# A change to a kernel

A Trainium2 kernel in raw Bass. Each change is traced through the code before it is run; then its result is given, and at the end why.

## The inputs

From the reference program:

~~~python
kernel_name = 'mk_gnn_preln_d2_gnn_r8_f19c20'
~~~

The reference program's inputs, by name, type and shape:

~~~text
x: float32 [6250, 128]
src: int32 [206250]
dst: int32 [206250]
edge_attr_64: float32 [206250, 64]
L0_gnn_W1: float32 [128, 128]
L0_gnn_b1: float32 [128]
L0_gnn_W2: float32 [128, 128]
L0_gnn_b2: float32 [128]
L1_gnn_u: float32 [64, 64]
L1_gnn_w1: float32 [256, 256]
L1_gnn_b1: float32 [256]
L1_gnn_w2: float32 [256, 256]
L1_gnn_b2: float32 [256]
L1_gnn_w3: float32 [256, 128]
L1_gnn_b3: float32 [128]
~~~

## The kernel

This version passes the check below. Parts that the changes do not touch are left out, as marked.

~~~python
import itertools
from contextlib import ExitStack
import concourse.bass as bass
from concourse import mybir
ALU = mybir.AluOpType
ACT = mybir.ActivationFunctionType
AX = mybir.AxisListType
F32 = mybir.dt.float32
F16 = mybir.dt.float16
I32 = mybir.dt.int32
I16 = mybir.dt.int16
P = 128
N, F = 6250, 128
E = 206250
HI = -(-N // P)
NP = HI * P
# ... lines 17 to 29 left out
NB = NG // BG
BN = BG * GN
# ... lines 32 to 52 left out
EF = 64
HOT = AQ * AC * AW + EF - AW
# ... lines 55 to 70 left out
AROUNDS = -(-NP // AW)
assert RP * RT * SR == E and RP <= P
assert OVER % AC == 0 and 0 < OVER < AE and TURNS * AQ * AU == AT and AU % AS == 0
def build(nc, x, src, dst, attr, W1, b1, W2, b2, u, w1, c1, w2, c2, w3, c3, out):
    with ExitStack() as top:
        def sb(name, shape, dt, ctx=top):
            return ctx.enter_context(nc.sbuf_tensor(name, shape, dt))
        def ps(name, shape, ctx):
            return ctx.enter_context(nc.psum_tensor(name, shape, F32))
        def sem(name, ctx=top):
            return ctx.enter_context(nc.semaphore(name))
        def scratch(name, shape, dt):
            return nc.dram_tensor(name, shape, dt, kind="Internal").ap()
# ... lines 84 to 90 stand in the diff
        pstart = sb("pstart", [TP, FETCHES], F32)
        pcode = sb("pcode", [TP, FETCHES], F32)
# ... lines 93 to 99 left out
        W1_sb = sb("W1_sb", [P, F], F32)
        agg = sb("agg", [2 * EF, NP + AW], F32)
# ... lines 102 to 127 left out
        def inverse_root(ch, y, root, d, t):
            ch.link(nc.vector.reciprocal(y, root))
            ch.link(nc.vector.tensor_tensor(t, y, y, ALU.mult))
            ch.link(nc.vector.tensor_tensor(t, t, d, ALU.mult))
            ch.link(nc.vector.tensor_scalar(t, t, -0.5, 1.5, ALU.mult, ALU.add))
            ch.link(nc.vector.tensor_tensor(y, y, t, ALU.mult))
# ... lines 134 to 153 left out
        TB = 4
        BATCH = [(k, min(TB, HI - k)) for k in range(0, HI, TB)]
# ... lines 156 to 167 left out
        g_all = sb("g_all", [P, HI, 2, F], F16)
        g_hi, g_lo = g_all[:, :, 0, :], g_all[:, :, 1, :]
        operand_ctx = top.enter_context(ExitStack())
        scaled = sb("scaled", [P, 2, GB, F], F32, operand_ctx)
        gap = sb("gap", [P, 6 * F], F32, operand_ctx)
        h = sb("h", [P, HI, F], F32, operand_ctx)
        with ExitStack() as ph:
# ... lines 175 to 200 left out
            most_i = sb("most_i", [1, 1], I32, ph)
            rnd = sb("rnd", [1, 1], F32, ph)
# ... lines 203 to 210 stand in the diff
            turn_n = sb("turn_n", [TP, FETCHES, PN], F32, ph)
            ones_p = sb("ones_p", [P, 1], F32, ph)
            norm = sb("norm", [P, 1], F32, ph)
            bound = sb("bound", [P, 1], F32, ph)
            arows = sb("arows", [P, AU, AQ, AC, EF], F32, ph)
# ... lines 216 to 225 left out
            next_p = small_p[:, 0, 0:HI]
            mx_p = small_p[0:1, 0, 64:64 + HI]
# ... lines 228 to 238 stand in the diff
            s_const = sem("s_const", ph)
            s_codes = sem("s_codes", ph)
# ... lines 241 to 266 left out
            s_shift = sem("s_shift", ph)
            s_w = sem("s_w1", ph)
# ... lines 269 to 280 left out
            s_norm_p = sem("s_norm_p", ph)
            s_norm = sem("s_norm", ph)
# ... lines 283 to 297 left out
            def _(sp):
# ... lines 299 to 347 left out
                sp.wait_ge(s_w, 32)
            @block.gpsimd
            def _(pool):
# ... lines 351 to 389 left out
                nc.gpsimd.tensor_scalar(sdis[:, :], dis[:, :], SC1, 0.0, ALU.mult, ALU.add).then_inc(s_sdis, 1)
# ... lines 391 to 409 left out
            def _(dve):
# ... lines 411 to 419 left out
                def add_unit(r, i, k):
# ... lines 421 to 425 left out
                    for q in range(AQ):
                        dve.wait_ge(s_moved, n * AQ + (q + AS * AQ))
                        nc.vector.tensor_tensor(agg[:, bass.ds(at[q], AW)], agg[:, bass.ds(at[q], AW)],
                                                agg_p[:, k % AS, q * EF:q * EF + AW], ALU.add).then_inc(s_moved, 1)
# ... lines 430 to 435 left out
                nc.vector.tensor_scalar(ident[:, :], rel[:, :], 0.0, None, ALU.is_equal).then_inc(s_iota, 1)
# ... lines 437 to 455 left out
                nc.vector.tensor_scalar(tgt[:, :], tgt[:, :], -0.5, None, ALU.add).then_inc(s_halfway, 1)
# ... lines 457 to 469 left out
                for n in range(UNITS_A):
# ... lines 471 to 481 left out
                    elif m == 7:
# ... lines 483 to 486 left out
                        nc.vector.tensor_scalar(var[:, :], mean_var[:, :, 1], EPS, None, ALU.add).then_inc(s_var, 1)
                        dve.wait_ge(s_w, 32)
                        nc.vector.tensor_tensor(square[:, :], W1_sb[:, :], W1_sb[:, :], ALU.mult).then_inc(s_square, 1)
                        nc.vector.memset(ones_p[:, :], 1.0).then_inc(s_square, 1)
                    elif m == 10:
                        dve.wait_ge(s_root, 1)
                        inverse_root(ch, rstd[:, :], root[:, :], var[:, :], tmp[:, :])
                        nc.vector.scalar_tensor_tensor(out=shift[:, :], in0=mean_var[:, :, 0], scalar=-1.0,
                                                       in1=rstd[:, :], op0=ALU.mult, op1=ALU.mult).then_inc(s_shift, 1)
# ... lines 496 to 518 left out
                    elif m == 11:
                        dve.wait_ge(s_recounted, HI)
                        ch.link(nc.vector.tensor_scalar(cnt2[:, :], sign2[:, :], 0.5, SR / 2.0, ALU.mult, ALU.add))
                        nc.vector.scalar_tensor_tensor(out=cnt[:, 0:HI], in0=cnt[:, 0:HI], scalar=float(SR),
                                                       in1=cnt2[:, :], op0=ALU.mult, op1=ALU.add).then_inc(s_first, 1)
                    elif m == 13:
# ... lines 525 to 528 left out
                        nc.vector.tensor_scalar(deg[:, :], deg[:, :], 1.0, 1.0, ALU.add, ALU.max).then_inc(s_var, 1)
# ... lines 530 to 554 left out
                    elif m == 12:
                        dve.wait_ge(s_norm, 1)
# ... lines 557 to 569 left out
                with dve.If(rounds > 1):
                    with dve.Fori(1, rounds) as r:
                        nc.vector.tensor_scalar(iota_w[:, :], iota_w[:, :], float(AW), None, ALU.add).then_inc(s_turn, 1)
# ... lines 573 to 584 left out
            def _(act):
# ... lines 586 to 602 left out
                act.dma_start(W1_sb[:, :], W1).then_inc(s_w, 16)
                with nc.allow_non_contiguous_dma(reason="a bias, one element per partition"):
                    act.dma_start(b1_sb[:, :], b1.rearrange("(p a) -> p a", a=1)).then_inc(s_w, 16)
                for f, (t, c, n) in enumerate(AFILL):
                    act.wait_ge(s_aturned, f + 1)
                    nc.scalar.copy(relT[:, t:AT:2, c:c + n].rearrange("p q c -> p c q"),
# ... lines 609 to 611 left out
                nc.scalar.copy(hist[:, :], hist_p[:, :]).then_inc(s_hist, 1)
                act.wait_ge(s_hist_p, 2)
                nc.scalar.copy(tiles[:, :], tiles_p[:, :]).then_inc(s_hist, 1)
# ... lines 615 to 622 left out
                nc.scalar.activation(root[:, :], var[:, :], ACT.Sqrt).then_inc(s_root, 1)
                act.wait_ge(s_norm_p, 1)
                nc.scalar.activation(norm[:, :], norm_p[:, :], ACT.Sqrt).then_inc(s_norm, 1)
                act.wait_ge(s_shift, 1)
                for i, (k, n) in enumerate(BATCH):
                    for c in range(k, k + n):
# ... lines 629 to 639 stand in the diff
                    if i == 2:
                        act.wait_ge(s_pads, 2)
# ... lines 642 to 649 left out
                def scale(q):
# ... lines 651 to 653 left out
                    for c in range(n):
                        ins = nc.scalar.activation(scaled[:, q % 2, c, :], h[:, k + c, :], ACT.Identity,
                                                   scale=sdis[:, k + c:k + c + 1])
                    ins.then_inc(s_scaled, 1)
                    act.wait_ge(s_scaled, q + 1)
                    nc.scalar.copy(g_hi[:, k:k + n, :], scaled[:, q % 2, 0:n, :]).then_inc(s_hi, 1)
                act.wait_ge(s_stored, 48)
                act.wait_ge(s_sdis, 1)
# ... lines 662 to 668 stand in the diff
                def sum_unit(r, i, k):
                    n = (r * TURNS + i) * AU + k
# ... lines 671 to 673 left out
                    for q in range(AQ):
                        for c in range(AC):
                            e = (q * AC + c) * AW
                            t = c % 2 * EF
                            ins = nc.tensor.matmul(agg_p[t:t + EF, k % AS, q * EF:(q + 1) * EF], arows[:, k, q, c, :],
                                                   hot[:, k % AS, e:e + EF], start=(c < 2), stop=(c >= AC - 2))
                    ins.then_inc(s_summed, 1)
                pe.wait_ge(s_iota, 4)
                for f, (t, c, n) in enumerate(AFILL):
# ... lines 683 to 685 left out
                    for k in range(n):
                        ins = nc.tensor.transpose(tp[:, f % 2, k * AH:(k + 1) * AH],
                                                  arel[:, t, :].rearrange("q (p c) -> q c p", c=AC)[:, c + k, :],
                                                  ident[0:AH, 0:AH])
                    ins.then_inc(s_aturned, 1)
                for t in range(2):
                    nc.tensor.transpose(last_p[:, t * AH:(t + 1) * AH], arel[:, t, AE - 1:AE], ident[0:AH, 0:AH]
# ... lines 693 to 704 left out
                for n in range(UNITS_A):
                    sum_unit(0, n // AU, n % AU)
                    m = n - 2 * AU
                    if m == 8:
                        pe.wait_ge(s_square, 2)
                        pe.wait_ge(s_row_f, 1)
                        nc.tensor.matmul(norm_p[:, :], square[:, :], ones_p[:, :], start=True, stop=True
# ... lines 712 to 717 stand in the diff
                        nc.tensor.matmul(next_p[:, :], corner[:, :], cnt[:, 1:HI + 1], start=False, stop=True
                                         ).then_inc(s_small_p, 2)
                        nc.tensor.transpose(firstT_p[:, :], cnt[:, 0:HI], ident[:, :]).then_inc(s_small_p, 1)
                    elif m == 14:
                        pe.wait_ge(s_next, 1)
                        nc.tensor.transpose(nextT_p[:, :], next_sb[:, :], ident[:, :]).then_inc(s_small_p, 1)
                    elif m == 16:
                        pe.wait_ge(s_dis, 1)
                        pe.wait_ge(s_mxT, 1)
                        nc.tensor.transpose(disT_p[:, :], dis[:, :], ident[:, :]).then_inc(s_small_p, 1)
                        nc.tensor.transpose(mx_p[:, :], mxT[:, :], ident[0:HI, 0:HI]).then_inc(s_small_p, 1)
                    elif m == 21:
                        pe.wait_ge(s_startT, 16)
                        pe.wait_ge(s_disT, 1)
                        nc.tensor.transpose(start_p[:, :], startT[:, 0:TP * PN:PN], ident[0:FETCHES, 0:FETCHES]
# ... lines 733 to 741 left out
        GP, GN4 = BN // 4, 4
        TURN = [NB - 2, NB - 1] + list(range(NB - 2))
# ... lines 744 to 746 left out
        M1, M2 = w1.shape[1] // P, w2.shape[1] // P
        assert M1 == M2 and DONE[NB] == HI
        KU = F + EF
        HALVES = [(range(i, i + GN4 // 2), slice(i * GP, (i + GN4 // 2) * GP)) for i in range(0, GN4, GN4 // 2)]
# ... lines 751 to 756 left out
        total = sb("total", [P, NP], F32)
        g2 = total[:, :].bitcast(F16).rearrange("p (c s f) -> p c s f", s=2, f=F)
        total2 = g_all[:, :, :, :].rearrange("p c s f -> p (c s f)").bitcast(F32)
        h0 = ql_1[:, :, :, :, :].rearrange("p h k s t -> p h (k s t)").rearrange("p h (c f) -> p h c f", f=F)
        uv = sb("uv", [P, 2, 4, F], F32)
# ... lines 762 to 765 left out
        z1 = sb("z1", [P, M1, BN], F32)
        a1 = sb("a1", [P, M1, BN], F32)
        z2 = sb("z2", [P, M2, BN], F32)
        a2 = sb("a2", [P, M2, BN], F32)
        hT = sb("hT2", [P, BN], F32)
        yT = sb("yT", [P, BN], F32)
# ... lines 772 to 784 stand in the diff
        u_sb = sb("u_sb", [EF, 1], F32)
        c1_sb = sb("c1_sb", [P, M1], F32)
# ... lines 787 to 794 stand in the diff
        with ExitStack() as ph:
            loops_set = sem("loops_set", ph)
# ... lines 797 to 799 left out
            lin_p = ps("lin_p", [P, 4, F], ph)
# ... lines 801 to 803 left out
            y_p = win_p[0:GP, 0, 0:GN4 * F].rearrange("p (k f) -> p k f", f=F)
            half_p = [code_p[:, 0, :, :].rearrange("p k w -> p (k w)"), dense_p[:, 0, 0:BN // 2]]
            ylast_p = [lin_p[0:GP, 0:GN4 // 2, :],
                       dense_p[0:GP, 1, 0:GN4 // 2 * F].rearrange("p (k f) -> p k f", f=F)]
            s_w = sem("s_w2", ph)
# ... lines 809 to 812 left out
            s_c1 = sem("s_c1", ph)
            s_pad = sem("s_pad2", ph)
            turned = sem("turned", ph)
# ... lines 816 to 828 left out
            small_ready = [sem(f"small_ready{h}", ph) for h in range(2)]
            stored = [sem(f"stored{h}", ph) for h in range(2)]
            xh_ready = sem("xh_ready", ph)
            across_ready = [sem(f"across_ready{h}", ph) for h in range(2)]
            joined = sem("joined", ph)
            h_halved = sem("h_halved", ph)
# ... lines 835 to 854 left out
            s_chain = sem("s_chain", ph)
            s_stage = sem("s_stage", ph)
# ... lines 857 to 863 stand in the diff
                eng.sem_inc(s_stage, 1)
                eng.wait_ge(s_stage, 5 * n)
            class Rounds:
                def __init__(self, layer):
                    self.layer = layer
                    self.turned = sem(f"turned_r{layer}", ph)
# ... lines 870 to 882 left out
                def gpsimd(self, pool, rounds):
                    def fetch(r, i, h):
                        gate(pool, self.turned, r * NB + i * 2 + (h + 1))
# ... lines 886 to 888 left out
                    def next_round(r):
                        nc.gpsimd.tensor_scalar(start_1[:, :], start_1[:, :], float(P), float(E), ALU.add, ALU.min
# ... lines 891 to 977 left out
                def tensor(self, pe, rounds, g):
                    def turn_codes(r, b, h):
# ... lines 980 to 984 left out
                        ins.then_inc(self.turned, 1)
# ... lines 986 to 1016 left out
                    pe.sem_inc(self.turned, 2)
# ... lines 1018 to 1036 left out
            def _(sp):
                def load_weights():
                    sp.dma_start(W_sb[:, :], W2).then_inc(s_w, 16)
                    sp.dma_start(w1a[:, :], w1[0:F, :]).then_inc(s_w, 16)
                    for t in range(2):
                        sp.dma_start(w1b[t * EF:(t + 1) * EF, :], w1[F:KU, :]).then_inc(s_w, 16)
                    sp.dma_start(w1u[:, :], w1[KU:KU + EF, :]).then_inc(s_w, 16)
# ... lines 1044 to 1049 stand in the diff
                        sp.dma_start(b2_row[:, :], b2.rearrange("(a n) -> a n", a=1).to_broadcast([P, F])
                                     ).then_inc(s_w, 16)
                        sp.dma_start(c3_sb[:, :], c3.rearrange("(p a) -> p a", a=1)).then_inc(s_vec, 16)
                        sp.dma_start(c2_sb[:, :], c2.rearrange("(m p) -> p m", p=P)).then_inc(s_vec, 16)
                def load_x(e):
                    b, h = TURN[e], e % 2
                    n = (min((b + 1) * BN, N) - b * BN) // GP
                    sp.dma_start(xt[0:GP, h, 0:n, :],
                                 x[b * BN:b * BN + n * GP, :].rearrange("(k p) f -> p k f", p=GP)
                                 ).then_inc(small_ready[h], 16)
                    if n < GN4:
# ... lines 1061 to 1070 stand in the diff
                        sp.wait_ge(joined, e - 1)
                    else:
                        sp.wait_ge(lo_ready, NB)
                    for t in range(2):
                        sp.dma_start(across[t * EF:(t + 1) * EF, h, :],
                                     agg[(1 - t) * EF:(2 - t) * EF, b * BN:(b + 1) * BN]
                                     ).then_inc(across_ready[h], 16)
                def small_loads(e):
# ... lines 1079 to 1087 stand in the diff
                        next_stage(sp, n)
                    load_weights()
                    for e in range(NB):
                        load_across(e)
                        small_loads(e)
                with sp.Else():
                    load_x(0)
                    load_x(1)
# ... lines 1096 to 1104 stand in the diff
                    load_across(1)
                    for e in range(2, NB):
                        sp.wait_ge(dense2_done, e - 1)
                        sp.wait_ge(saved[TURN[e] % 2], 16 * (TURN[e] // 2 + 1))
                        sp.dma_start(adj[:, e % 2, :, :], adj_d[:, :, TURN[e] * BN:(TURN[e] + 1) * BN]
                                     ).then_inc(adj_ready[e % 2], 16)
                        small_loads(e)
                        load_across(e)
                sp.wait_ge(s_vec, 16 * 2)
# ... lines 1114 to 1124 stand in the diff
                    b, h = TURN[e], e % 2
                    n = (min((b + 1) * BN, N) - b * BN) // GP
                    if e == NB - 1:
                        for i, (ks, cols) in enumerate(HALVES):
                            pool.wait_ge(y_added, e + i + 1)
                            pool.dma_start(out[b * BN + cols.start:b * BN + cols.stop, :]
                                           .rearrange("(k p) f -> p k f", p=GP),
                                           xt[0:GP, h, ks[0]:ks[-1] + 1, :]).then_inc(stored[h], 16)
                        return
                    pool.wait_ge(y_added, e + 1)
                    pool.dma_start(out[b * BN:b * BN + n * GP, :].rearrange("(k p) f -> p k f", p=GP),
                                   xt[0:GP, h, 0:n, :]).then_inc(stored[h], 16)
                    if n < GN4:
                        pool.dma_start(out[b * BN + n * GP:N, :], xt[0:N - b * BN - n * GP, h, n, :]
# ... lines 1139 to 1158 left out
                with pool.Else():
# ... lines 1160 to 1163 left out
                    for b in range(2, NB):
                        pool.wait_ge(turned, b - 1)
# ... lines 1166 to 1178 left out
                            pcode[:, b * 2:b * 2 + 2].unsqueeze(2).to_broadcast([TP, 2, P - PN]), ALU.subtract
                        ).then_inc(relative1, 1)
# ... lines 1181 to 1186 stand in the diff
                def vectors():
                    nc.vector.tensor_scalar(scale_own[:, :], dis[:, :], inv[:, 0:1], None, ALU.mult).then_inc(s_ident, 1)
                    nc.vector.tensor_scalar(scale_next[:, :], dis[:, :], scale2[:, 0:1], None, ALU.mult
                                            ).then_inc(s_ident, 1)
                def small_vectors():
                    dve.wait_ge(s_small, 1)
                    dve.wait_ge(s_w, 16 * W_LOADS)
# ... lines 1194 to 1199 stand in the diff
                    dve.wait_ge(lin1_done, t + 1)
                    dve.wait_ge(s_ident, VECTORS)
# ... lines 1202 to 1204 left out
                    for k in range(DONE[t + 1] - c):
                        ins = nc.vector.scalar_tensor_tensor(
                            out=uv[:, t % 2, k, :], in0=lin_p[:, k, :], scalar=scale_own[:, c + k:c + k + 1],
                            in1=b1_row[:, :], op0=ALU.mult, op1=ALU.add)
# ... lines 1209 to 1214 left out
                def join(e):
                    b, h = TURN[e], e % 2
                    dve.wait_ge(across_ready[h], 32 * (e // 2 + 1))
                    nc.vector.tensor_tensor(agg[:, b * BN:(b + 1) * BN], agg[:, b * BN:(b + 1) * BN],
                                            across[:, h, :], ALU.add).then_inc(joined, 1)
                def finish_halves(e, h):
# ... lines 1221 to 1223 left out
                    for z, a, z_ready, a_ready in ((z1, a1, z1_ready, a1_ready), (z2, a2, z2_ready, a2_ready)):
                        for i, (ks, cols) in enumerate(HALVES):
                            for q in range(M1):
                                dve.wait_ge(z_ready, (e + i) * M1 + (q + 1))
                                nc.vector.scalar_tensor_tensor(out=a[:, q, cols], in0=z[:, q, cols], scalar=SLOPE,
                                                               in1=z[:, q, cols], op0=ALU.mult, op1=ALU.max
                                                               ).then_inc(a_ready, 1)
                    for i, (ks, cols) in enumerate(HALVES):
                        dve.wait_ge(y_done, e + i + 1)
                        of = slice(ks[0], ks[-1] + 1)
                        nc.vector.tensor_tensor(xt[0:GP, h, of, :], xt[0:GP, h, of, :], ylast_p[i], ALU.add
                                                ).then_inc(y_added, 1)
                def finish(e):
                    b, h = TURN[e], e % 2
                    step = [0]
                    def link(ins):
                        step[0] += 1
# ... lines 1241 to 1247 stand in the diff
                        ins = nc.vector.scalar_tensor_tensor(
                            out=hl[0:GP, k, :], in0=lin_p[0:GP, k, :], scalar=scale_out[0:GP, b * 4 + k:b * 4 + k + 1],
                            in1=b2_row[0:GP, :], op0=ALU.mult, op1=ALU.add).then_inc(t_ready, 1)
                    dve.wait_ge(t_ready, (e + 1) * GN4)
                    dve.wait_ge(xh_ready, e + 1)
                    link(nc.vector.scalar_tensor_tensor(out=xt[0:GP, h, :, :], in0=hl[0:GP, :, :], scalar=0.0,
                                                        in1=xt[0:GP, h, :, :], op0=ALU.max, op1=ALU.add))
                    for k in range(GN4):
                        step[0] += 1
                        nc.vector.bn_stats(stats[0:GP, k, :], xt[0:GP, h, k, :]).then_inc(s_chain, 1)
                    dve.wait_ge(s_chain, e * CHAIN + step[0])
                    for k in range(GN4):
# ... lines 1260 to 1262 left out
                    nc.vector.tensor_scalar(var[0:GP, :], mean_var[0:GP, :, 1], EPS, None, ALU.add
                                            ).then_inc(var_ready, 1)
                    dve.wait_ge(root_ready, e + 1)
                    link(nc.vector.reciprocal(rstd[0:GP, :], root[0:GP, :]))
                    link(nc.vector.tensor_tensor(tmp[0:GP, :], rstd[0:GP, :], rstd[0:GP, :], ALU.mult))
                    link(nc.vector.tensor_tensor(tmp[0:GP, :], tmp[0:GP, :], var[0:GP, :], ALU.mult))
                    link(nc.vector.tensor_scalar(tmp[0:GP, :], tmp[0:GP, :], -0.5, 1.5, ALU.mult, ALU.add))
                    link(nc.vector.tensor_tensor(rstd[0:GP, :], rstd[0:GP, :], tmp[0:GP, :], ALU.mult))
                    nc.vector.scalar_tensor_tensor(out=shift[0:GP, :], in0=mean_var[0:GP, :, 0], scalar=-1.0,
                                                   in1=rstd[0:GP, :], op0=ALU.mult, op1=ALU.mult
# ... lines 1273 to 1278 left out
                    for z, a, z_ready, a_ready in ((z1, a1, z1_ready, a1_ready), (z2, a2, z2_ready, a2_ready)):
                        for q in range(M1):
                            dve.wait_ge(z_ready, e * M1 + (q + 1))
                            nc.vector.scalar_tensor_tensor(out=a[:, q, :], in0=z[:, q, :], scalar=SLOPE,
                                                           in1=z[:, q, :], op0=ALU.mult, op1=ALU.max
# ... lines 1284 to 1287 left out
                    nc.vector.tensor_tensor(xt[0:GP, h, :, :], xt[0:GP, h, :, :], y_p[:, :, :], ALU.add
                                            ).then_inc(y_added, 1)
                nc.vector.memset(xt[:, 1, GN4 - 1, :], 0.0).then_inc(s_pad, 1)
                nc.vector.tensor_copy(ident16[:, :], ident[:, :]).then_inc(s_ident, 1)
# ... lines 1292 to 1341 left out
            def _(act):
                def take_codes(b):
                    act.wait_ge(turned, b + 1)
# ... lines 1345 to 1350 left out
                def take_block(b):
                    act.wait_ge(dense_done, b + 1)
                    nc.scalar.copy(total[:, b * BN:(b + 1) * BN], dense_p[:, b % 2, 0:BN]).then_inc(taken, 1)
                def high(t):
# ... lines 1355 to 1362 left out
                    nc.scalar.copy(g2[:, c:c + n, 0, :], uv[:, t % 2, 0:n, :]).then_inc(hi_ready, 1)
                def keep_own(sums, n):
                    for i, (k, m) in enumerate(BATCH):
                        act.wait_ge(own_done, n * len(BATCH) + i + 1)
                        nc.scalar.copy(sums[:, k * P:(k + m) * P], dense_p[:, i % 2, 0:m * P]).then_inc(own_kept, 1)
                def take(e):
# ... lines 1369 to 1371 left out
                    nc.scalar.copy(tot[:, e % 2, :], dense_p[:, e % 2, 0:BN]).then_inc(tot_ready, 1)
                def finish_halves(e, h):
                    for ks, cols in HALVES:
                        for k in ks:
                            ins = nc.scalar.activation(hl[0:GP, k, :], xt[0:GP, h, k, :], ACT.Relu,
                                                       bias=shift[0:GP, k:k + 1], scale=rstd[0:GP, k:k + 1])
                        ins.then_inc(hl_ready, 1)
                    for z, bias, zp_done, z_ready in ((z1, c1_sb, z1p_done, z1_ready),
                                                      (z2, c2_sb, z2p_done, z2_ready)):
                        for i, (ks, cols) in enumerate(HALVES):
                            for q in range(M1):
                                act.wait_ge(zp_done, (e + i) * M1 + (q + 1))
                                nc.scalar.activation(z[:, q, cols], win_p[:, i * M1 + q, 0:BN // 2], ACT.Identity,
# ... lines 1385 to 1389 left out
                def finish(e):
                    h = e % 2
                    act.wait_ge(var_ready, e + 1)
                    nc.scalar.activation(root[0:GP, :], var[0:GP, :], ACT.Sqrt).then_inc(root_ready, 1)
# ... lines 1394 to 1397 left out
                    for k in range(GN4):
                        ins = nc.scalar.activation(hl[0:GP, k, :], xt[0:GP, h, k, :], ACT.Relu,
                                                   bias=shift[0:GP, k:k + 1], scale=rstd[0:GP, k:k + 1])
                    ins.then_inc(hl_ready, 1)
                    for z, bias, zp_done, z_ready in ((z1, c1_sb, z1p_done, z1_ready),
                                                      (z2, c2_sb, z2p_done, z2_ready)):
                        for q in range(M1):
                            act.wait_ge(zp_done, e * M1 + (q + 1))
# ... lines 1406 to 1410 left out
                with act.If(rounds > 1):
# ... lines 1412 to 1418 left out
                    keep_own(total2, 1)
                    next_stage(act, 4)
# ... lines 1421 to 1427 stand in the diff
                    take_codes(0)
                    for b in range(NB):
# ... lines 1430 to 1433 left out
                        for j in range(BG):
                            for k in range(GW):
                                n = b * WINDOWS + j * GW + k
                                act.wait_ge(built, n + 1)
                                nc.scalar.copy(adj[:, b % 2, :, j * GN + k * WN:j * GN + (k + 1) * WN],
# ... lines 1439 to 1443 left out
                                high(b - 2)
                    for t in (NB - 2, NB - 1):
# ... lines 1446 to 1452 stand in the diff
            @block.tensor
            def _(pe):
                def turn_codes(b):
# ... lines 1456 to 1458 left out
                    for k in range(2):
                        for t in range(2):
                            ins = nc.tensor.transpose(code_p[:, t, k, :], ql_1[:, b % 2, k, :, t], ident[0:TP, 0:TP])
                    ins.then_inc(turned, 1)
# ... lines 1463 to 1487 left out
                def first_linear(t):
# ... lines 1489 to 1491 left out
                    for k in range(DONE[t + 1] - c):
                        ins = nc.tensor.matmul(lin_p[:, k, :], total[:, (c + k) * P:(c + k + 1) * P], W1_sb[:, :],
                                               start=True, stop=True)
                    ins.then_inc(lin1_done, 1)
                def small_products():
                    pe.wait_ge(s_w, 16 * W_LOADS)
# ... lines 1498 to 1504 stand in the diff
                        if n * len(BATCH) + i >= 2:
                            pe.wait_ge(own_kept, n * len(BATCH) + i - 1)
# ... lines 1507 to 1510 left out
                        ins.then_inc(own_done, 1)
                def stages(e, sums):
# ... lines 1513 to 1519 stand in the diff
                            pe.wait_ge(tot_ready, e + 1)
                        for k in range(GN4):
                            of = (tot[:, h, k * GP:(k + 1) * GP] if sums is None
                                  else sums[:, b * BN + k * GP:b * BN + (k + 1) * GP])
                            ins = nc.tensor.matmul(lin_p[0:GP, k, :], of, W_sb[:, :], start=True, stop=True)
                        ins.then_inc(lin_done, 1)
                    def attributes():
# ... lines 1527 to 1529 left out
                        for q in range(M1):
                            rows = slice(q * EF, (q + 1) * EF)
                            nc.tensor.matmul(zz_p[:, q, :], w1b[rows, q * P:(q + 1) * P],
                                             agg[rows, b * BN:(b + 1) * BN], start=True, stop=False)
                    def turn_back():
# ... lines 1535 to 1537 left out
                        for k in range(GN4):
                            ins = nc.tensor.transpose(turn_p[:, k * GP:(k + 1) * GP], hl[0:GP, k, :],
                                                      ident[0:GP, 0:GP])
                        ins.then_inc(turn_done, 1)
                    def mlp1():
                        pe.wait_ge(hT_ready, e + 1)
                        for q in range(M1):
                            nc.tensor.matmul(zz_p[:, q, :], w1a[:, q * P:(q + 1) * P], hT[:, :],
                                             start=False, stop=True).then_inc(z1p_done, 1)
                    def mlp2():
                        for k in range(M1):
                            pe.wait_ge(a1_ready, e * M1 + (k + 1))
                            for q in range(M2):
                                if k == 0 and q > 0:
                                    pe.wait_ge(z1_ready, e * M1 + (q + 1))
                                ins = nc.tensor.matmul(zz_p[:, q, :], w2_sb[:, k, q * P:(q + 1) * P],
                                                       a1[:, k, :], start=(k == 0), stop=(k == M1 - 1))
                                if k == M1 - 1:
                                    ins.then_inc(z2p_done, 1)
                    def mlp3():
                        for k in range(M2):
                            pe.wait_ge(a2_ready, e * M2 + (k + 1))
                            ins = nc.tensor.matmul(yT_p[:, :], w3_sb[:, k, :], a2[:, k, :],
                                                   start=(k == 0), stop=(k == M2 - 1))
                        ins.then_inc(yT_done, 1)
                    def turn_y():
                        pe.wait_ge(yT_ready, e + 1)
                        for k in range(GN4):
                            ins = nc.tensor.transpose(y_p[:, k, :], yT[:, k * GP:(k + 1) * GP], ident[:, :])
                        ins.then_inc(y_done, 1)
                    return [linear, attributes, turn_back, mlp1, mlp2, mlp3, turn_y]
                def last_stages(sums):
# ... lines 1570 to 1591 left out
                    for i, (ks, cols) in enumerate(HALVES):
                        for k in range(M1):
                            pe.wait_ge(a1_ready, (e + i) * M1 + (k + 1))
                            for q in range(M2):
                                if k == 0 and q > 0:
                                    pe.wait_ge(z1_ready, (e + i) * M1 + (q + 1))
# ... lines 1598 to 1602 left out
                    for i, (ks, cols) in enumerate(HALVES):
                        for k in range(M2):
                            pe.wait_ge(a2_ready, (e + i) * M2 + (k + 1))
# ... lines 1606 to 1694 left out
~~~

## The check

Each version is built for the chip and then run in the instruction-level simulator with its race detector on. The run must end, and the outputs must be finite and agree with the reference within bounds. A version can fail by a data race, a semaphore race, a deadlock, NaN or inf, wrong values, a read of memory that it has not written, or a refusal by the build. The simulator fills memory that was never written with NaN and refuses most reads of bytes that still belong to an earlier tile.

## Change 1, to the kernel above

~~~diff
--- before.py
+++ after.py
@@ -84,7 +84,7 @@
         ql_d = scratch("ql_d", (EP, 2), F32)
         first_d = scratch("first_d", (NP,), F32)
         dis_d = scratch("dis_d", (NP,), F32)
-        h_d = scratch("h_d", (NP, F), F32)
+        rs_d = scratch("rs_d", (2 * NP,), F32)
         adj_d = scratch("adj_d", (P, HI, NP), F16)
         ident = sb("ident", [P, P], F32)
         dis = sb("dis", [P, HI], F32)
@@ -203,8 +203,11 @@
             cap = sb("cap", [1, AROUNDS], F32, ph)
             stats = sb("stats1", [P, HI, 6], F32, ph)
             mean_var = sb("mean_var1", [P, HI, 2], F32, ph)
-            var, root, tmp, rstd, shift, deg, droot, dtmp, sdis = (sb(f"{n}_x", [P, HI], F32, ph) for n in (
-                "var", "root", "tmp", "rstd", "shift", "deg", "droot", "dtmp", "sdis"))
+            var, root, tmp, deg, droot, dtmp, sdis = (sb(f"{n}_x", [P, HI], F32, ph) for n in (
+                "var", "root", "tmp", "deg", "droot", "dtmp", "sdis"))
+            rs = sb("rs", [P, 2, HI], F32, ph)
+            rstd, shift = rs[:, 0, :], rs[:, 1, :]
+            rsT = sb("rsT", [2 * HI, P], F32, ph)
             square = sb("square", [P, F], F32, ph)
             node_i = sb("node_i", [TP, FETCHES, PN], I32, ph)
             hi_n = sb("hi_n", [TP, FETCHES, PN], I32, ph)
@@ -228,11 +231,14 @@
             rank_p = ps("rank_p", [P, 512], ph)
             norm_p, hist_p, order_p = rank_p[:, 0:1], rank_p[:, 64:64 + HI], rank_p[:, 256:256 + HI]
             tiles_p = rank_p[0:HI, 128:128 + P]
+            rsT_p = rank_p[0:2 * HI, 3 * P:4 * P]
             last_p = small_p[0:1, 0, 256:256 + AT]
             firstT_p, nextT_p, disT_p = (small_p[0:HI, 1, k * P:(k + 1) * P] for k in range(3))
             start_p = small_p[0:TP, 1, 3 * P:3 * P + FETCHES]
             s_h = sem("s_h1", ph)
-            s_h_d = sem("s_h_d", ph)
+            s_rsT_p = sem("s_rsT_p", ph)
+            s_rsT = sem("s_rsT", ph)
+            s_rs_d = sem("s_rs_d", ph)
             s_edges = sem("s_edges", ph)
             s_iota = sem("s_iota", ph)
             s_targets = sem("s_targets", ph)
@@ -629,11 +635,11 @@
                         ins = nc.scalar.activation(h[:, c, :], h[:, c, :], ACT.Relu, bias=shift[:, c:c + 1],
                                                    scale=rstd[:, c:c + 1])
                     ins.then_inc(s_h, 1)
-                    if i % 4 == 0:
-                        c = max(k - 3 * TB, 0)
-                        act.wait_ge(s_h, i + 1)
-                        act.dma_start(h_d[c * P:(k + n) * P, :].rearrange("(c p) f -> p c f", p=P), h[:, c:k + n, :]
-                                      ).then_inc(s_h_d, 16)
+                    if i == 7:
+                        act.wait_ge(s_rsT_p, 1)
+                        nc.scalar.copy(rsT[:, :], rsT_p[:, :]).then_inc(s_rsT, 1)
+                        act.wait_ge(s_rsT, 1)
+                        act.dma_start(rs_d.rearrange("(r p) -> r p", p=P), rsT[:, :]).then_inc(s_rs_d, 16)
                     if i == 4:
                         act.wait_ge(s_var, 2)
                         nc.scalar.activation(droot[:, :], deg[:, :], ACT.Sqrt).then_inc(s_root, 1)
@@ -662,7 +668,8 @@
                 for q in range(len(SPLIT)):
                     scale(q)
                 hold_rounds(act, "act", s_most)
-                act.wait_ge(s_h_d, 16 * -(-len(BATCH) // 4))
+                act.wait_ge(s_h, len(BATCH))
+                act.wait_ge(s_rs_d, 16)
             @block.tensor
             def _(pe):
                 pe.sem_inc(s_summed, AU)
@@ -712,6 +719,10 @@
                                          ).then_inc(s_norm_p, 1)
                     elif m == 10:
                         rounds = attr_rounds(pe)
+                    elif m == 11:
+                        pe.wait_ge(s_shift, 1)
+                        nc.tensor.transpose(rsT_p[:, :], rs[:, :, :].rearrange("p t c -> p (t c)"), ident[:, :]
+                                            ).then_inc(s_rsT_p, 1)
                     elif m == 12:
                         pe.wait_ge(s_first, 1)
                         nc.tensor.matmul(next_p[:, :], below[:, :], cnt[:, 0:HI], start=True, stop=False)
@@ -772,13 +783,13 @@
         hl = sb("hl", [P, GN4, F], F32)
         xt = sb("xt", [P, 2, GN4, F], F32)
         late = adj_all[:, 2 * HI * BN:2 * HI * BN + 2 * GU * UP * MV].bitcast(F32)
-        used = itertools.accumulate((2 * BN, F, M1 * P, M1 * P, M1 * P, M1 * M2 * P, M2 * F, F, GP, NB * 4), initial=0)
+        used = itertools.accumulate((2 * BN, F, M1 * P, M1 * P, M1 * P, M1 * M2 * P, M2 * F, F, GP, GP, NB * 4), initial=0)
         cuts = list(used)
         assert cuts[-1] <= GU * UP * MV
-        tot, W_sb, w1a, w1b, w1u, w2_sb, w3_sb, b2_row, dis_g, scale_out = (
+        tot, W_sb, w1a, w1b, w1u, w2_sb, w3_sb, b2_row, dis_g, rs_g, scale_out = (
             late[:, a:b] for a, b in zip(cuts, cuts[1:]))
         tot = tot.rearrange("p (h n) -> p h n", h=2)
-        w1u, dis_g = w1u[0:EF, :], dis_g[0:NB * 4, :]
+        w1u, dis_g, rs_g = w1u[0:EF, :], dis_g[0:NB * 4, :], rs_g[0:2 * NB * 4, :]
         w2_sb = w2_sb.rearrange("p (m n) -> p m n", m=M1)
         w3_sb = w3_sb.rearrange("p (m n) -> p m n", m=M2)
         b1_row = sb("b1_row", [P, F], F32)
@@ -787,8 +798,8 @@
         c2_sb = sb("c2_sb", [P, M2], F32)
         c3_sb = sb("c3_sb", [P, 1], F32)
         ident16 = sb("ident16", [P, P], F16)
-        scale_own = sb("scale_own", [P, HI], F32)
-        scale_next = sb("scale_next", [P, HI], F32)
+        rs_half = sb("rs_half", [P, 2, NB * 4], F32)
+        scale_own, scale_next = rs_half[:, 0, 0:HI], rs_half[:, 1, 0:HI]
         stats = sb("stats", [P, GN4, 6], F32)
         mean_var = sb("mean_var", [P, GN4, 2], F32)
         var, root, rstd, tmp, shift = (sb(f"{n}_l", [P, GN4], F32) for n in ("var", "root", "rstd", "tmp", "shift"))
@@ -857,7 +868,7 @@
             own_done = sem("own_done", ph)
             own_kept = sem("own_kept", ph)
             CHAIN = 16 + 3 * GN4
-            W_LOADS = 11
+            W_LOADS = 12
             VECTORS = 3
             def next_stage(eng, n):
                 eng.drain()
@@ -1044,6 +1055,7 @@
                     sp.dma_start(w2_sb[:, :, :], w2.rearrange("(m p) n -> p m n", p=P)).then_inc(s_w, 16)
                     sp.dma_start(w3_sb[:, :, :], w3.rearrange("(m p) n -> p m n", p=P)).then_inc(s_w, 16)
                     sp.dma_start(dis_g[:, :], dis_d.rearrange("(g p) -> g p", p=GP)).then_inc(s_w, 16)
+                    sp.dma_start(rs_g[:, :], rs_d.rearrange("(r p) -> r p", p=GP)).then_inc(s_w, 16)
                     with nc.allow_non_contiguous_dma(reason="vectors, one element per partition"):
                         sp.dma_start(u_sb[:, :], u[0:1, :].rearrange("a n -> n a")).then_inc(s_w, 16)
                         sp.dma_start(c1_sb[:, :], c1.rearrange("(m p) -> p m", p=P)).then_inc(s_w, 16)
@@ -1061,10 +1073,6 @@
                         sp.wait_ge(s_pad, 1)
                         sp.dma_start(xt[0:N - b * BN - n * GP, h, n, :], x[b * BN + n * GP:N, :]
                                      ).then_inc(small_ready[h], 16)
-                def load_h(e):
-                    b, h = TURN[e], e % 2
-                    sp.dma_start(h0[:, h, :, :], h_d[b * BN:(b + 1) * BN, :].rearrange("(k p) f -> p k f", p=GP)
-                                 ).then_inc(small_ready[h], 16)
                 def load_across(e):
                     b, h = TURN[e], e % 2
                     if e >= 2:
@@ -1079,9 +1087,7 @@
                     h = e % 2
                     if e >= 2:
                         sp.wait_ge(stored[h], 16 * (e // 2) + (16 if h else 0))
-                        sp.wait_ge(xh_ready, e - 1)
                     load_x(e)
-                    load_h(e)
                 sp.dma_start(b1_row[:, :], b1.rearrange("(a n) -> a n", a=1).to_broadcast([P, F])).then_inc(s_row, 16)
                 with sp.If(held["sp"] > 1):
                     for n in range(1, 6):
@@ -1096,9 +1102,6 @@
                     for b in range(NB - 2):
                         sp.wait_ge(evicted, (b + 1) * WINDOWS)
                         sp.dma_start(adj_d[:, :, b * BN:(b + 1) * BN], adj[:, b % 2, :, :]).then_inc(saved[b % 2], 16)
-                    for h in range(2):
-                        sp.wait_ge(turned, NB - 1 + h)
-                        load_h(h)
                     sp.wait_ge(built, NB * WINDOWS)
                     load_weights()
                     load_across(0)
@@ -1114,11 +1117,17 @@
             @block.gpsimd
             def _(pool):
                 def add_half(e):
-                    h = e % 2
-                    pool.wait_ge(small_ready[h], 32 * (e // 2 + 1) + (16 if h else 0))
-                    nc.gpsimd.tensor_scalar(out=h0[:, h, :, :], in0=h0[:, h, :, :], scalar1=0.5, scalar2=0.0,
-                                            op0=ALU.mult, op1=ALU.add).then_inc(h_halved, 1)
-                    pool.wait_ge(h_halved, e + 1)
+                    b, h = TURN[e], e % 2
+                    pool.wait_ge(s_c1, 4)
+                    pool.wait_ge(small_ready[h], 16 * (e // 2 + 1) + (16 if h else 0))
+                    for k in range(GN4):
+                        g = b * GN4 + k
+                        nc.gpsimd.tensor_scalar(h0[:, h, k, :], xt[0:GP, h, k, :], rs_half[0:GP, 0, g:g + 1],
+                                                rs_half[0:GP, 1, g:g + 1], ALU.mult, ALU.add).then_inc(h_halved, 1)
+                    pool.wait_ge(h_halved, e * (GN4 + 1) + GN4)
+                    nc.gpsimd.tensor_scalar(out=h0[:, h, :, :], in0=h0[:, h, :, :], scalar1=0.0, scalar2=0.0,
+                                            op0=ALU.max, op1=ALU.add).then_inc(h_halved, 1)
+                    pool.wait_ge(h_halved, (e + 1) * (GN4 + 1))
                     nc.gpsimd.tensor_tensor(out=xt[0:GP, h, :, :], in0=xt[0:GP, h, :, :], in1=h0[:, h, :, :], op=ALU.add
                                             ).then_inc(xh_ready, 1)
                 def store(e):
@@ -1181,6 +1190,7 @@
                         pool.wait_ge(relative1, b * 2 + 1)
                         nc.gpsimd.tensor_scalar(ql_1[:, h, :, 0:P - PN, 0], ql_1[:, h, :, 0:P - PN, 0], float(CLIP), None, ALU.min
                                                 ).then_inc(relative1, 1)
+                    pool.wait_ge(turned, NB)
                     outputs()
             @block.vector
             def _(dve):
@@ -1194,6 +1204,8 @@
                     nc.vector.tensor_tensor(c1_sb[:, :], c1_sb[:, :], lin_p[:, 0, 0:M1], ALU.add).then_inc(s_c1, 1)
                     nc.vector.tensor_scalar(scale_out[0:GP, :], lin_p[0:GP, 1, 0:NB * 4], inv2[0:GP, 0:1], 0.5,
                                             ALU.mult, ALU.mult).then_inc(s_c1, 1)
+                    nc.vector.tensor_scalar(rs_half[0:GP, :, :].rearrange("p t g -> p (t g)"),
+                                            lin_p[0:GP, 2, 0:2 * NB * 4], 0.5, None, ALU.mult).then_inc(s_c1, 1)
                     nc.vector.tensor_scalar(b2_row[:, :], b2_row[:, :], 0.5, None, ALU.mult).then_inc(s_c1, 1)
                 def add_bias(t):
                     c = DONE[t]
@@ -1241,7 +1253,7 @@
                         ins.then_inc(s_chain, 1)
                         dve.wait_ge(s_chain, e * CHAIN + step[0])
                     dve.wait_ge(lin_done, e + 1)
-                    dve.wait_ge(s_c1, 3)
+                    dve.wait_ge(s_c1, 4)
                     if e >= 1:
                         dve.wait_ge(turn_done, e)
                     for k in range(GN4):
@@ -1421,7 +1433,7 @@
                     general[1].scalar(act, rounds)
                     next_stage(act, 5)
                     act.wait_ge(s_vec, 16 * 2)
-                    act.wait_ge(s_c1, 3)
+                    act.wait_ge(s_c1, 4)
                     for e in range(NB):
                         finish(e)
                 with act.Else():
@@ -1446,7 +1458,7 @@
                         take_block(t)
                         high(t)
                     act.wait_ge(s_vec, 16 * 2)
-                    act.wait_ge(s_c1, 3)
+                    act.wait_ge(s_c1, 4)
                     for e in range(NB):
                         take(e)
                         finish(e)
@@ -1498,7 +1510,8 @@
                     for q in range(M1):
                         nc.tensor.matmul(lin_p[:, 0, q:q + 1], w1u[:, q * P:(q + 1) * P], u_sb[:, :],
                                          start=True, stop=True)
-                    nc.tensor.transpose(lin_p[0:GP, 1, 0:NB * 4], dis_g[:, :], ident[0:NB * 4, 0:NB * 4]
+                    nc.tensor.transpose(lin_p[0:GP, 1, 0:NB * 4], dis_g[:, :], ident[0:NB * 4, 0:NB * 4])
+                    nc.tensor.transpose(lin_p[0:GP, 2, 0:2 * NB * 4], rs_g[:, :], ident[0:2 * NB * 4, 0:2 * NB * 4]
                                         ).then_inc(s_small, 1)
                 def sum_own(g, n):
                     for i, (k, m) in enumerate(BATCH):
@@ -1513,7 +1526,7 @@
                     b, h = TURN[e], e % 2
                     def linear():
                         if e == 0:
-                            pe.wait_ge(s_c1, 3)
+                            pe.wait_ge(s_c1, 4)
                         else:
                             pe.wait_ge(t_ready, e * GN4)
                         if sums is None:
~~~

### Trace

1. The diff in its order.
- DRAM: `h_d` leaves, `rs_d` (2*NP,) arrives.
- Phase 1 SBUF: `rstd` and `shift` become views of `rs` [P, 2, HI], and `rsT` [2*HI, P] is new.
- Phase 1 PSUM: `rsT_p` takes columns 384:512 of `rank_p`. Semaphores `s_rsT_p`, `s_rsT`, `s_rs_d` replace `s_h_d`.
- Scalar queue: the `h_d` stores go; at `i == 7` there is a copy and one store; the end waits change.
- Tensor queue: a transpose at `m == 11`.
- Phase 2: `used` gains a GP and `rs_g` is cut. `scale_own` and `scale_next` become views of `rs_half` [P, 2, NB*4].
- `W_LOADS` 12, a load of `rs_g`; `load_h` and its waits go.
- `add_half` computes the half from `xt`; `pool.wait_ge(turned, NB)` is added.
- `small_vectors` gains a write, and `s_c1` waits go from 3 to 4.
- `small_products` gains a transpose.

2. Shapes. HI = 49 and NP = 6272. `dis_g` needs NB*BN = 6272, with BN at most 512. One fitting pair is BN = 448, NB = 14, GP = 112; the lines that set NG, BG and GN are left out. `rsT` has 98 rows of 128, and `rs_d` as (r p) with p = 128 also has 98 rows. Row c holds rstd of nodes c*128+p, and row 49+c holds shift. Read with p = GP, `rs_d` has 2*56 = 112 rows, matching `rs_g[0:2 * NB * 4]`. Since NP is a multiple of GP, row 56 begins exactly at shift. Transposed, column g is rstd of node g*GP+p, and column 56+g its shift. The view "p t g -> p (t g)" splits at 56. With `g = b * GN4 + k`, the first trip (e=0, b=12) takes 48..51, e=1 (b=13) takes 52..55, and e=13 (b=11) takes 44..47. All are inside 56. The layout closes.

3. Cuts. `used` has eleven sizes for eleven names, in order, with the new GP after the first one, where `rs_g` stands. The bound `GU * UP * MV` is left out, so the assertion cannot be evaluated. Phase 1 gains 512 bytes for `rsT`; `rs_half` gains at most tens of bytes. No total can be formed.

4. Does the new transpose harm `rank_p`? The columns used are 0, 64:113, 128:256, 256:305 and now 384:512, so no bytes overlap. The Trainium skill's PSUM page says a first matmul clears written-bits over the whole bank. The norm product at `m == 8` is a single start/stop product and is complete. No printed line leaves another group of the bank open at `m == 11`.

5. Does an engine read this bank meanwhile? The same page says two engines on one bank and quadrant collide even at different columns. The scalar queue runs `activation(root...)`, then `wait_ge(s_norm_p, 1)`, then `activation(norm[:, :], norm_p[:, :], ACT.Sqrt).then_inc(s_norm, 1)`. The transpose waits only for `s_shift`, raised by the vector engine at its `m == 10`, which needed `s_root`, not `s_norm`. The vector engine waits for `s_norm` only at `m == 12`. So the printed lines give no semaphore order from the norm read to the transpose. In time, the norm product precedes the tensor sums of the units at `m` = 9, 10 and 11. The one-column read follows it at once, if the scalar queue is idle. The transpose comes after those three units and after five chained vector operations plus the shift. Overlap in time is unlikely, and the bytes are disjoint. This stays a residual risk, not a certain failure.

6. Handshake at `i == 7`. BATCH has 13 entries, so i = 7 exists. The scalar queue waits at `i == 4` for `s_var` 2, raised at the vector engine's `m == 13`. The transpose at `m == 11` needs only `s_shift`, already raised before the scalar loop begins. No cycle appears. `wait_ge(s_rsT, 1)` guards the DMA read of `rsT`, and `wait_ge(s_rs_d, 16)` stands before the phase ends, so `rs_d` is landed.

7. The removed `act.wait_ge(s_h, i + 1)` also guarded `scale`, which reads `h`. Is a same-engine read after write now open? The last removed one was at i = 12, giving 13. The new `wait_ge(s_h, len(BATCH))` comes after the scales. The scalar engine is strict FIFO by the skill. `wait_ge(s_rsT, 1)` follows batches 0..7, because the copy that raises it is queued after them, so chunks 0..31 are finished. `scale(0)` reads from the start if SPLIT begins there. Its `wait_ge(s_scaled, 1)` then stands behind all 13 batches, so later scales read finished data. SPLIT and lines 651 to 653 are left out. The visible order supports closure for a first piece of under 32 chunks.

8. Loads. `load_weights` has W_sb, w1a, two w1b, w1u, w2, w3, dis_g, rs_g, u, c1, b2_row: twelve, matching `W_LOADS = 12`. `small_products` waits for all before reading `rs_g`. Its output, 112 columns in slot 2 of `lin_p`, fits 128. `s_small` moves to the later transpose; matmuls complete in order, so it covers the first too.

9. `s_c1` has four increments: c1, scale_out, rs_half, b2_row. The printed waits in linear, vector `finish`, scalar and gpsimd all ask for 4. `rs_half[0:GP]` is written before `add_half` reads it under `wait_ge(s_c1, 4)`.

10. Does the new write clobber `scale_own` or `scale_next` while they are needed? `add_bias` reads `scale_own` on the same vector queue that writes `rs_half`. The write comes after `s_small`. The place where `small_vectors` is called and the readers of `scale_next` are left out. The loads behind it wait in the Else branch for `built` at NB*WINDOWS, late in layer 1. The printed lines show no read after the write, and none before an ordering wait.

11. `h0` aliases `ql_1`. The removed waits were `turned` at NB-1+h on the load queue. The new writer is gpsimd, behind `wait_ge(turned, NB)`, which covers both halves. In the other branch, stages separate the uses. `turned` reaches NB from transposes whose data this queue already produced, so no cycle follows from that wait.

12. `small_ready`: e=0 gives 16, needs 16. e=1 has two DMAs, 32, needs 32. e=2 gives 32, needs 32. e=3 gives 48, needs 48. e=13 gives 16*7+16 = 128, as the formula says. Each next load of a half waits for `stored[h]`, so no later increment can fill an earlier count.

13. `h_halved`: five per e; the waits are 4 and 5 for e=0, 34 and 35 for e=6, 69 and 70 for e=13. Rewriting `h0[h]` at e follows the add of e-2 through `xh_ready`, `y_added`, `stored`, `small_ready`. The dropped `xh_ready` wait protected only the DMA into `h0`; `xt` is protected by `stored`.

14. Operands: all SBUF fp32 on gpsimd, two [GP, 1] scalars of one dtype, and no PSUM. Values: max(0, 0.5·rstd·x + 0.5·shift) equals half the relu stored before. Pad rows of `xt` are zeroed by the memset ahead of `s_pad`, so they stay finite.

15. Weighing. No certain fault was found. The riskiest new access is the transpose into `rank_p`, whose order against the norm read rests on timing rather than a semaphore; its data is ordered by `pe.wait_ge(s_shift, 1)`. Next are the hidden readers of `scale_next` and the space bound. The new `h0` write is closed by `pool.wait_ge(turned, NB)`. The forecast is a pass, with a bank race as the main alternative.

Verdict before the run: it passes the check (chance of passing: 77 in 100).

### Result

The version failed with a data race.

~~~text
PsumBankConflict: PSUM bank conflict (core 0): PE WRITE(rank_p) and the earlier Activation READ(rank_p) both use PSUM bank 7, partitions 0-31, and nothing orders them: the earlier instruction is Activation instruction #66 and engine PE is only synchronized with Activation instructions through #65.
Prior Instruction I-4134 : ACT Activation wait:S[s_norm_p]>=1 out=[dt.float32@norm_set:[[1, 128], [1, 1]]] in=[dt.float32@rank_p_set:[[512, 128], [1, 1]], 0, 1, 0] func=ActivationFunctionType.Sqrt  update:S[s_norm]++1
Current Instruction I-5214 :  PE Matmult wait:S[s_shift]>=1 out=[dt.float32@rank_p_set+384:[[512, 98], [1, 128]]] in=[dt.float32@ident_set:[[128, 128], [1, 128]], dt.float32@rs_set:[[98, 128], [1, 98]]] start_tensor_calc=True stop_tensor_calc=True is_transpose=True tile_size=(128, 128) tile_position=(0, 0)  update:S[s_rsT_p]++1
~~~

## Trying a fix

Step 5 found this fault. Activation instruction #66, the norm read of `rank_p` raising `s_norm`, is unordered before PE's `rsT_p` write at column 384 of bank 7; `s_shift` covers Activation only through #65. The transpose must also wait for `s_norm`.

~~~diff
--- before.py
+++ after.py
@@ -722,4 +722,5 @@
                     elif m == 11:
                         pe.wait_ge(s_shift, 1)
+                        pe.wait_ge(s_norm, 1)
                         nc.tensor.transpose(rsT_p[:, :], rs[:, :, :].rearrange("p t c -> p (t c)"), ident[:, :]
                                             ).then_inc(s_rsT_p, 1)
~~~

The scalar queue raises `s_norm` when its read completes, so the transpose can no longer meet it. That read needs `s_norm_p` from the tensor queue's `m == 8`, which precedes `m == 11`, so no cycle arises. No count or space changes. What remains is a hidden fault: a reader of `h` or `scale_next` in left-out lines, or another use of `rank_p`. A pass is the likelier outcome. Chance of passing: 80 in 100.

The patched version passed the check.

The pass confirms that the missing order from the norm read to the transpose was what stopped this version, though the patched version was not run on a chip. The line cures the fault. It gives up only a possible overlap: the transpose and the unit sums queued after it now stand behind the norm read. All of the change is kept, and the printed lines show no second place to mend.

## Why change 1 failed

The rule that decides comes from the PSUM page of the Trainium skill: guard by bank and quadrant, not by address. Before the change, the printed lines put no tensor write into `rank_p` after the norm product, so that read needed no wait on the tensor queue. On a chip, an actual overlap raises `PSUM_COLLISION` and can corrupt the read norm.

The trace in hindsight. Step 5 went wrong in its close. It found the exact pair and wrote that "the printed lines give no semaphore order from the norm read to the transpose". It then set this aside with "Overlap in time is unlikely, and the bytes are disjoint". The bytes do not matter under the bank rule that the same step had cited. Distance in time is no order, and the check's race detector looks for order.

The step also rested the prompt read on the condition "if the scalar queue is idle". The printed queue order (root Sqrt, norm wait, norm Sqrt) against the source of `s_shift` already gave the failure.

Step 15 repeated the error by forecasting a pass over an access whose order "rests on timing rather than a semaphore".

The space bound of step 3, the ordering of `scale` on `h` that step 7 left partly open and the hidden readers of `scale_next` in step 10 stand unchanged in the patched version, so none of them failed this check. The recounted values in steps 8, 12 and 13 hold, as does the arithmetic of step 2 for the sizes it takes.

To carry over. When a matmul or transpose is placed in unused columns of a shared PSUM bank, list every read and write by another engine that touches the same bank and a 32-partition quadrant of the new output. For each one find the semaphore order, direct or through other engines, that makes the earlier access complete before the later one starts. Disjoint columns and a long gap in the schedule order nothing.
